# Decoder layer: self-attention, context convolution with normalisation, and gated two-layer experts

A Trainium2 kernel in raw Bass, and a series of changes to it. Each change is traced through the code, then its result is given.

The layer runs as three phases, `attention`, `convolution` and `experts`, which pass results through DRAM tensors and an SBUF tensor of logits. In `convolution` each of the 32 heads moves through a software pipeline whose stages `early`, `front`, `split`, `conv`, `tail`, `out` and `last` handle different heads in one step. The tensor engine convolves pair products of the context with the taps into two alternating pairs of PSUM banks, `y_bank[0]` and `y_bank[1]`, as float32r high and low parts. The vector engine multiplies those banks by the query into nine 128-column slices of `terms`, which Pool adds, a vector reduction and an accumulating matmul add up. Order between engines within a phase, and between most dependent instructions of one engine, comes from counted semaphores such as `conv_done`, `terms_done` and `half_summed`.

## The inputs

The reference program's inputs, by name, type and shape:

~~~text
x: float32 [16, 256, 512]
ctx_2048: float32 [16, 256, 512]
L0_attn_Wqkv: float32 [1536, 512]
L0_attn_bqkv: float32 [1536]
L0_attn_Wo: float32 [512, 512]
L0_attn_bo: float32 [512]
L0_xattn_ssm_kernel: float32 [32, 512]
L0_xattn_D: float32 [32]
L0_ffn_gate_w: float32 [8, 512]
L0_ffn_w1: float32 [8, 512, 2048]
L0_ffn_b1: float32 [8, 2048]
L0_ffn_w2: float32 [8, 2048, 512]
L0_ffn_b2: float32 [8, 512]
~~~

## The kernel

This version passes the check below. Parts that the changes do not touch are left out, as marked.

~~~python
from contextlib import ExitStack
import concourse.bass as bass
from concourse import mybir
F32 = mybir.dt.float32
F32R = mybir.dt.float32r
BF16 = mybir.dt.bfloat16
I32 = mybir.dt.int32
U32 = mybir.dt.uint32
ALU = mybir.AluOpType
ACT = mybir.ActivationFunctionType
AX = mybir.AxisListType
P = 128
B, T, C = 16, 256, 512
KT = C // P
NT = T // P
NHEAD, HD = 16, 32
GH = P // HD
SCALE = float(HD) ** -0.5
EPS = 1e-5
MAGIC = float(0x5F3759DF)
MASKED = -1.0e30
def view(ap, offset, dims):
    return bass.AP(tensor=ap.tensor, offset=ap.offset + offset, ap=[list(ap.ap[0])] + [list(d) for d in dims])
def ge(eng, sem, count):
    if isinstance(count, int) and count <= 0:
        return
    eng.wait_ge(sem, count)
def wait_apart(eng, sem, count, passed):
    eng.wait_ge(sem, count)
    if not isinstance(count, int):
        eng.sem_inc(passed, 1)
def newton_rsqrt(pool, sem, passed, base, y, v, a):
    n = 0
    for _ in range(3):
        for op in range(4):
# ... lines 36 to 45 left out
            if n < NEWTON:
                wait_apart(pool, sem, base + n, passed)
NEWTON = 12
NEWTON15 = 15
CH, CI = 32, 8
TAPW = C + P
KX = CI * B + 64
PAIR = 576
HALVES = ((0, 320), (320, 576))
POOL_LOW = 2
TERM = 9 * P
CONST_LOADS = 3 + 3 * KT
# ... lines 58 to 71 left out
def attention(nc, x, Wqkv, bqkv, Wo, bo, cos_t, sin_t, ssm_kernel, ssm_D, x_mid, taps_d):
    with ExitStack() as ctx:
        def sb(name, shape, dt=F32):
            return ctx.enter_context(nc.sbuf_tensor(name, shape, dt))
        def sem(name):
            return ctx.enter_context(nc.semaphore(name))
# ... lines 78 to 86 left out
        stats, mean_var = sb("stats", [P, NT, 6]), sb("mean_var", [P, NT, 2])
        var_eps, rstd, newt = sb("var_eps", [P, NT]), sb("rstd", [P, NT]), sb("newt", [P, NT])
        xT_hi, xT_lo = sb("xT_hi", [P, KT, T], F32R), sb("xT_lo", [P, KT, T], F32R)
        q_rot, q_sin = sb("q_rot", [P, 2, 2, T]), sb("q_sin", [P, 2, 2, T])
# ... lines 91 to 100 left out
        psum = [ctx.enter_context(nc.psum_tensor(f"attn_bank{i}", [P, 512], F32)) for i in range(8)]
# ... lines 102 to 124 left out
        def place(g, r):
            return r * 4 + g
# ... lines 127 to 131 left out
        QK_TILES = ((0, 1), (4, 5), (2, 3), (6, 7))
        AFTER_QK = (4, 6, 8, 9)
        ROTATED = (6, 8, 10, 11)
# ... lines 135 to 151 left out
            def body(b0, b1, b2, b3):
                if b3:
                    row3 = sp.snap(b3.n)
                    ge(sp, x_mid_stored, b3.n * 32)
                    sp.dma_start(x_res, x[row3].rearrange("(t p) c -> p t c", p=P)).then_inc(res_loaded, 16)
                if b0:
                    row = sp.snap(b0.n)
                    sp.wait_ge(xt_done, b0.n * 2)
                    sp.dma_start(x_in[:], x[row].rearrange("(t p) c -> p t c", p=P)).then_inc(x_loaded, 16)
                if b1:
                    ge(sp, scores_done, b1.n * 12 - 12)
                    for i in range(4):
                        stack, low, high = (q_stack, 64, (0, 32)) if i % 2 == 0 else (k_stack, 32, (0, 64))
                        g0 = 2 * (i // 2)
                        sp.wait_ge(r_hi_done, b1.n * 4 + (i + 1))
                        sp.wait_ge(r_lo_done, b1.n * 4 + (i + 1))
                        for at, src in ((high[0], r_hi), (high[1], r_hi), (low, r_lo)):
                            dst = stack[b1.parity][at:at + HD].rearrange("d (r g) t -> d r g t", r=GH)[:, :, g0:g0 + 2, :]
                            sp.dma_start(dst.bitcast(F32), src[:, i % 2, :].bitcast(F32)).then_inc(stacked[b1.parity][i], 16)
                if b3:
                    for t in range(NT):
                        sp.wait_ge(x_mid_done, b3.n * 2 + (t + 1))
                        sp.dma_start(xm[t * P:(t + 1) * P, row3, :], x_res[:, t, :]).then_inc(x_mid_stored, 16)
# ... lines 175 to 177 left out
        def _(pool):
# ... lines 179 to 182 left out
            pool.wait_ge(zeroed, 2)
            pool.affine_select(out=ident[:], in_=ident[:], compare_op=ALU.not_equal, fill=1.0, base=0,
                               pattern=[[-1, P]], channel_multiplier=1).then_inc(zeroed, 1)
            pool.affine_select(out=mask_b[:], in_=mask_b[:], compare_op=ALU.is_ge, fill=MASKED, base=0,
                               pattern=[[-1, P]], channel_multiplier=1).then_inc(const_built, 1)
            pool.wait_ge(zeroed, 3)
            pool.tensor_copy(ident_b[:], ident[:]).then_inc(const_built, 1)
            def newton(b):
                pool.wait_ge(guess_done, b.n + 1)
                newton_rsqrt(pool, newton_done, pool_passed, b.n * NEWTON, rstd[:], var_eps[:], newt[:])
            newton(Batch(0, 0))
            pool.wait_ge(taps_loaded, 32)
# ... lines 195 to 207 left out
            def body(b0, b1, b2, b3):
                for s in range(12):
                    if s == 3 and b3:
                        pool.wait_ge(res_loaded, b3.n * 16 + 16)
                        bo_both = view(bo_rows[:], 0, [[0, NT], [1, C]])
                        pool.tensor_tensor(x_res, x_res, bo_both, ALU.add).then_inc(res_biased, 1)
                    if s == 2 and b3:
                        scale_y(b3, 3)
                    if s in (5, 8, 11) and b2:
                        scale_y(b2, (s - 5) // 3)
                    if s in AFTER_QK and b1:
                        i = AFTER_QK.index(s)
                        pool.wait_ge(qk_out, b1.n * 4 + (i + 1))
                        pool.wait_ge(sin_done, b1.n * 4 + (i + 1))
                        cos2 = view(cos_s[:], 0, [[0, 2], [1, T]])
                        pool.tensor_tensor(q_rot[:, i % 2], q_rot[:, i % 2], cos2, ALU.mult).then_inc(cos_done, 1)
                        pool.wait_ge(cos_done, b1.n * 4 + (i + 1))
                        pool.tensor_tensor(q_rot[:, i % 2], q_rot[:, i % 2], q_sin[:, i % 2], ALU.add).then_inc(rot_done, 1)
                    if s == 4 and b0:
                        newton(b0)
            schedule(pool, body)
        @block.scalar
        def _(act):
# ... lines 231 to 239 left out
            for w in range(16):
                act.wait_ge(w_turned, w + 1)
                dst, src = weight_dst(wT_hi, woT_hi, psum, w)
                act.activation(dst, src, ACT.Copy).then_inc(w_hi_done, 1)
            act.wait_ge(const_loaded, 16 * CONST_LOADS)
            act.wait_ge(taps_stored, 32)
            def exps(b, u):
# ... lines 247 to 249 left out
                if u % 3 == 0:
                    ge(act, inv_done, b.n * 4 + (g - 3))
                for j, r in enumerate(heads):
                    cols = slice(j * nk, (j + 1) * nk)
                    ins = act.activation(probs[:, u % 2, cols], s_bank[u % 2][:, cols], ACT.Exp,
                                         bias=neg_max[:, u, j:j + 1], scale=SCALE,
                                         accum_out=row_sum[:, qt, 4 * g + r:4 * g + r + 1])
                ins.then_inc(exp_done, 1)
            def p_high(b, u):
                act.wait_ge(pt_done, b.n * 12 + (u + 1))
                ge(act, pv_done, b.n * 12 + (u - 1))
                act.activation(p_hi[:, u % 2, :], t_bank[u % 2][:], ACT.Copy).then_inc(p_hi_done, 1)
            def cross(b, g):
                act.wait_ge(pv_done, b.n * 12 + (3 * g + 3))
                ge(act, ysum_done, b.n * 4 + g)
                src = y_bank[:].rearrange("p (t h w d) -> p t h w d", t=NT, h=GH, w=2)[:, :, :, 1, :]
                act.activation(y_cross[:], src, ACT.Copy).then_inc(cross_out, 1)
            def body(b0, b1, b2, b3):
                for s in range(12):
                    bank = g_bank[(s - 1) % 3]
                    if s in ROTATED and b1:
# ... lines 271 to 276 left out
                        act.activation(r_hi[:, i % 2, :], q_rot[:, i % 2].rearrange("p m t -> p (m t)"),
                                       ACT.Copy).then_inc(r_hi_done, 1)
                    if s in (1, 2) and b1:
                        t = s - 1
                        act.wait_ge(xt_done, b1.n * 2 + (t + 1))
                        ge(act, v_done, b1.n * 2)
                        act.activation(xT_hi[:, :, t * P:(t + 1) * P], bank[:].rearrange("p (k t) -> p k t", k=KT),
                                       ACT.Copy).then_inc(xt_hi_done, 1)
                    if s in AFTER_QK and b1:
                        i = AFTER_QK.index(s)
                        act.wait_ge(qk_done, b1.n * 4 + (i + 1))
                        ge(act, r_lo_done, b1.n * 4 + (i - 1))
                        for m, tile in enumerate(QK_TILES[i]):
                            ins = act.activation(q_rot[:, i % 2, m, :], bank[:, m * T:(m + 1) * T], ACT.Identity,
                                                 bias=bias_qk[:, tile:tile + 1])
                        ins.then_inc(qk_out, 1)
                    if s in (5, 7) and b3:
# ... lines 294 to 296 left out
                        for k in range(KT):
                            ins = act.activation(yT_hi[:, k, t * P:(t + 1) * P], bank[:, k * P:(k + 1) * P],
                                                 ACT.Identity, bias=bias_v[:, k:k + 1])
                        ins.then_inc(yt_hi_done, 1)
                    if s in (3, 10) and b1:
# ... lines 302 to 305 left out
                        act.activation(v_split[b1.parity][:, t, :, 0, :], bank[:].rearrange("p (h d) -> p h d", d=HD),
                                       ACT.Copy).then_inc(v_hi_done, 1)
                    if s == 2 and b3:
                        cross(b3, 3)
# ... lines 310 to 319 left out
        def _(dve):
            def norm_stats(b):
# ... lines 322 to 329 left out
                dve.wait_ge(stats_chain, b.n * 6 + 5)
                dve.tensor_scalar(newt[:].bitcast(I32), var_eps[:].bitcast(I32), 1, None,
                                  ALU.logical_shift_right).then_inc(stats_chain, 1)
                dve.wait_ge(stats_chain, b.n * 6 + 6)
                dve.tensor_scalar(rstd[:].bitcast(I32), newt[:].bitcast(I32), -1.0, MAGIC,
                                  ALU.mult, ALU.add).then_inc(guess_done, 1)
            def norm_apply(b):
                dve.wait_ge(newton_done, b.n * NEWTON + NEWTON)
                for t in range(NT):
                    dve.tensor_scalar(x_in[:, t, :], x_in[:, t, :], mean_var[:, t, 0:1], rstd[:, t:t + 1],
                                      ALU.subtract, ALU.mult).then_inc(xn_done, 1)
            norm_stats(Batch(0, 0))
# ... lines 342 to 432 left out
        def _(pe):
            def split_product(out, lhs, rhs, first, last):
                pe.matmul(out, lhs[0], rhs[0], start=first, stop=False)
                pe.matmul(out, lhs[0], rhs[1], start=False, stop=False)
                return pe.matmul(out, lhs[1], rhs[0], start=False, stop=last)
# ... lines 438 to 447 left out
            def scores(b, u):
                g, qt, heads, nk = unit(u)
                ge(pe, exp_done, b.n * 12 + (u - 1))
                if u % 6 == 0:
                    for i in (u // 3, u // 3 + 1):
                        pe.wait_ge(stacked[b.parity][i], b.k * 48 + 48)
                for j, r in enumerate(heads):
                    h = place(g, r)
                    out = s_bank[u % 2]
# ... lines 457 to 466 left out
            def values(b, u):
# ... lines 468 to 474 left out
                nb = nk // P
                for j, r in enumerate(heads):
                    col = (qt * GH + r) * 2 * HD
                    for k in range(nb):
# ... lines 479 to 491 left out
            def project_qk(b, i, bank):
                for m, tile in enumerate(QK_TILES[i]):
                    for k in range(KT):
                        cols = slice(tile * P, (tile + 1) * P)
                        ins = split_product(bank[:, m * T:(m + 1) * T], (wT_hi[:, k, cols], wT_lo[:, k, cols]),
                                            (xT_hi[:, k, :], xT_lo[:, k, :]), k == 0, k == KT - 1)
                ins.then_inc(qk_done, 1)
            def project_rows(lhs, rhs, cols, rcols, bank, done):
                for k in range(KT):
                    ins = split_product(bank[:], (lhs[0][:, k, cols], lhs[1][:, k, cols]),
                                        (rhs[0][:, k, rcols], rhs[1][:, k, rcols]), k == 0, k == KT - 1)
                ins.then_inc(done, 1)
            def general(s, b1, b3):
                bank = g_bank[s % 3]
# ... lines 506 to 553 left out
            def body(b0, b1, b2, b3):
                for s in range(12):
                    if b2:
                        scores(b2, s)
                    if s == 0 and b3:
                        turn_probs(b3, 11)
                    if s >= 1 and b2:
                        turn_probs(b2, s - 1)
                    general(s, b1, b3)
                    if s <= 1 and b3:
                        values(b3, s + 10)
                    if s >= 2 and b2:
                        values(b2, s - 2)
# ... lines 567 to 573 left out
def rotary_tables():
# ... lines 575 to 581 left out
    return np.cos(angle).T[freq].copy(), np.sin(angle).T[freq] * sign
def backwards(rows):
    return view(rows, P - 1, [[P, KT], [-1, P]])
class Head:
    def __init__(self, k, parity):
# ... lines 587 to 592 left out
    def head(self, d):
        if isinstance(self.n, int) and not 0 <= self.n + d < CH:
            return None
        return Head(self.k + (self.parity + d) // 2, (self.parity + d) % 2)
# ... lines 597 to 606 left out
def split_product(pe, out, lhs, rhs, first, last):
    pe.matmul(out, lhs[0], rhs[0], start=first, stop=False)
    pe.matmul(out, lhs[0], rhs[1], start=False, stop=False)
    return pe.matmul(out, lhs[1], rhs[0], start=False, stop=last)
def convolution(nc, x_mid, ctx_in, taps_d, gate_w, logits, x_out, zT_d):
    with ExitStack() as ctx:
        def sb(name, shape, dt=F32):
            return ctx.enter_context(nc.sbuf_tensor(name, shape, dt))
        def sem(name):
            return ctx.enter_context(nc.semaphore(name))
# ... lines 617 to 627 left out
        terms = [sb(f"terms{i}", [P, KT, TERM]) for i in range(2)]
        acc = sb("acc", [P, KT, P])
        zT_hi, zT_lo = sb("zT_hi", [P, KT, P], F32R), sb("zT_lo", [P, KT, P], F32R)
        stats, mean_var = sb("conv_stats", [P, 2, 6]), sb("conv_mean_var", [P, 2, 2])
        var_eps, rstd, newt = sb("conv_var_eps", [P, 2]), sb("conv_rstd", [P, 2]), sb("conv_newt", [P, 2])
        minus_mean, shift = sb("minus_mean", [P, 2]), sb("shift", [P, 2])
        half_var, three_halves = sb("half_var", [P, 2]), sb("three_halves", [P, 1])
        psum = [ctx.enter_context(nc.psum_tensor(f"conv_bank{i}", [P, 512], F32)) for i in range(8)]
# ... lines 636 to 644 left out
        S = {nm: sem("conv_" + nm) for nm in names}
# ... lines 646 to 652 left out
            def body(step):
                early, front, split, tail, out = (step.head(d) for d in (3, 2, 1, -1, -2))
                if tail:
                    h = sp.snap(tail.n)
                    ge(sp, S["out_done"], tail.n)
                    sp.dma_start(res_rows[:], mid_v[bass.ds(h * P, P), :]).then_inc(S["res_loaded"], 16)
                if split:
                    h = sp.snap(split.n)
                    ge(sp, S["conv_done"], split.n * 4 - 4)
                    for w, dst in ((0, taps_hi), (1, taps_lo)):
                        band = taps_d[w, h, :]
                        band = bass.AP(tensor=band.tensor, offset=band.offset, ap=[[1, P], [1, C]])
                        sp.dma_start(dst[split.parity][:].bitcast(F32), band).then_inc(taps_loaded[split.parity], 16)
                if early:
                    h = sp.snap(early.n)
                    ge(sp, S["ctx_turned"], early.n)
                    src = ctx_in[:, bass.ds(h * CI, CI), :].rearrange("b i c -> i b c")
                    sp.dma_start(ctx_rows[:], src).then_inc(S["ctx_loaded"], 16)
                if front:
                    h = sp.snap(front.n)
                    ge(sp, S["mid_normed"], front.n)
                    sp.dma_start(mid_rows[:], mid_v[bass.ds(h * P, P), :]).then_inc(S["mid_loaded"], 16)
                if tail:
                    h = sp.snap(tail.n)
                    sp.wait_ge(S["out_done"], tail.n + 1)
                    sp.dma_start(x_out[h], out_rows[:]).then_inc(S["out_stored"], 16)
                if out:
                    h = sp.snap(out.n)
                    sp.wait_ge(S["z_lo_done"], out.n + 1)
                    sp.dma_start(zT_d[0, h], zT_hi[:].bitcast(F32)).then_inc(S["z_stored"], 16)
                    sp.dma_start(zT_d[1, h], zT_lo[:].bitcast(F32)).then_inc(S["z_stored"], 16)
            conv_schedule(body)(sp)
            sp.wait_ge(S["out_stored"], 16 * CH)
            sp.wait_ge(S["z_stored"], 32 * CH)
        @block.gpsimd
        def _(pool):
            pool.memset(ident[:], 0.0).then_inc(S["zeroed"], 1)
            pool.wait_ge(S["zeroed"], 1)
            pool.affine_select(out=ident[:], in_=ident[:], compare_op=ALU.not_equal, fill=1.0, base=0,
                               pattern=[[-1, P]], channel_multiplier=1).then_inc(S["const_built"], 1)
            def body(step):
                front, split, tail = (step.head(d) for d in (2, 1, -1))
                if split:
                    pool.wait_ge(S["kv_hi_done"], split.n + 1)
                    pool.tensor_tensor(kv_lo[split.parity][:, 0:POOL_LOW], pairs[split.parity][:, 0:POOL_LOW],
                                       kv_hi[split.parity][:, 0:POOL_LOW].bitcast(F32),
                                       ALU.subtract).then_inc(S["kv_lo0_done"], 1)
                if tail:
                    pool.wait_ge(S["terms_done"], tail.n * 4 + 4)
                    t = terms[tail.parity]
                    for j, (a, b) in enumerate(((5, 4), (7, 6), (5, 7))):
                        if j == 2:
                            pool.wait_ge(S["half_summed"], tail.n * 3 + 2)
                        pool.tensor_tensor(t[:, :, a * P:(a + 1) * P], t[:, :, a * P:(a + 1) * P],
                                           t[:, :, b * P:(b + 1) * P], ALU.add).then_inc(S["half_summed"], 1)
                if front:
                    pool.wait_ge(S["kT_out"], front.n * 2 + 2)
                    ge(pool, S["kv_lo0_done"], front.n - 1)
                    ge(pool, S["kv_lo_done"], front.n - 1)
                    k, p = kT[:], pairs[front.parity][:]
                    row = [KX, KT]
                    pool.tensor_tensor(view(p, 0, [[PAIR, KT], [P, 2], [1, P]]), view(k, 0, [row, [0, 2], [1, P]]),
                                       view(k, 0, [row, [B, 2], [1, P]]), ALU.mult).then_inc(S["pairs_done"], 1)
                    pool.tensor_tensor(view(p, 320, [[PAIR, KT], [P, 2], [1, P]]), view(k, 0, [row, [0, 2], [1, P]]),
                                       view(k, 2 * B, [row, [B, 2], [1, P]]), ALU.mult).then_inc(S["pairs_done"], 1)
                    pool.tensor_tensor(view(p, 256, [[PAIR, KT], [1, 64]]), view(k, 0, [row, [1, 64]]),
                                       view(k, 64, [row, [1, 64]]), ALU.mult).then_inc(S["pairs_done"], 1)
            conv_schedule(body)(pool)
        @block.scalar
        def _(act):
            def newton(step):
                done, base = S["newton_done"], (step.n + 1) * NEWTON15
                act.wait_ge(S["guess_done"], step.n + 2)
                act.activation(newt[:], rstd[:], ACT.Square).then_inc(done, 1)
                for i in range(3):
                    act.wait_ge(done, base + 5 * i + 1)
                    for w in range(2):
                        act.activation(newt[:, w:w + 1], newt[:, w:w + 1], ACT.Identity, bias=three_halves[:],
                                       scale=half_var[:, w:w + 1]).then_inc(done, 1)
                    act.wait_ge(done, base + 5 * i + 3)
                    for w in range(2):
                        act.activation(rstd[:, w:w + 1], rstd[:, w:w + 1], ACT.Identity, scale=newt[:, w:w + 1]).then_inc(done, 1)
                    act.wait_ge(done, base + 5 * i + 5)
                    if i < 2:
                        act.activation(newt[:], rstd[:], ACT.Square).then_inc(done, 1)
                for w in range(2):
                    ins = act.activation(shift[:, w:w + 1], minus_mean[:, w:w + 1], ACT.Identity, scale=rstd[:, w:w + 1])
                ins.then_inc(S["shift_done"], 1)
            def norm_apply(step, w, out, rows, done):
                act.wait_ge(S["shift_done"], step.n + 2)
                act.activation(out, rows, ACT.Identity, bias=shift[:, w:w + 1], scale=rstd[:, w:w + 1]).then_inc(done, 1)
            def body(step):
                front, split, out, last = (step.head(d) for d in (2, 1, -2, -3))
                if split:
                    act.wait_ge(S["pairs_done"], split.n * 3 + 3)
                    ge(act, S["conv_done"], split.n * 4 - 4)
                    act.activation(kv_hi[split.parity][:], pairs[split.parity][:], ACT.Copy).then_inc(S["kv_hi_done"], 1)
                if front:
                    act.wait_ge(S["ctx_turned"], front.n + 1)
                    ge(act, S["pairs_done"], front.n * 3)
                    src = kT_bank[:].rearrange("p (k t) -> p k t", k=KT)
                    act.activation(kT[:, :, 0:P], src, ACT.Copy).then_inc(S["kT_out"], 1)
                    act.activation(kT[:, :, P:KX], src[:, :, 0:64], ACT.Copy).then_inc(S["kT_out"], 1)
                if split or out:
                    newton(step)
                if last:
                    at = last.n if isinstance(last.n, int) else act.snap(last.n)
                    act.wait_ge(S["logits_done"], last.n + 1)
                    act.activation(logits[:, bass.ds(at * CI, CI)], logit_bank[:, 0:CI], ACT.Copy).then_inc(S["logits_out"], 1)
                if out:
                    ge(act, S["z_turned"], out.n)
                    norm_apply(step, 1, z_rows[:], out_rows[:], S["out_normed"])
                if split:
                    ge(act, S["mid_turned"], split.n)
                    norm_apply(step, 0, backwards(q_rows[:]), mid_rows[:].rearrange("p (k c) -> p k c", k=KT), S["mid_normed"])
                if out:
                    act.wait_ge(S["z_turned"], out.n + 1)
                    ge(act, S["z_stored"], out.n * 32)
                    ge(act, S["logits_done"], out.n)
                    act.activation(zT_hi[:], z_bank[:].rearrange("p (k t) -> p k t", k=KT), ACT.Copy).then_inc(S["z_hi_done"], 1)
                if split:
                    act.wait_ge(S["mid_turned"], split.n + 1)
                    ge(act, S["terms_done"], split.n * 4 - 4)
                    src = qT_bank[:].rearrange("p (k t) -> p k t", k=KT)
                    q = qT[split.parity]
                    act.activation(q[:, :, 0:P], src, ACT.Copy).then_inc(S["qT_out"], 1)
                    act.activation(q[:, :, P:KX], src[:, :, 0:64], ACT.Copy).then_inc(S["qT_out"], 1)
            conv_schedule(body)(act)
        @block.vector
        def _(dve):
# ... lines 783 to 793 left out
            dve.wait_ge(S["terms_zeroed"], 4)
            def norm_stats(h, w, rows):
                dve.bn_stats(stats[:, w, :], rows).then_inc(stats_chain[w], 1)
            def norm_mean_var(h, w):
                wait_apart(dve, stats_chain[w], h.n * 2 + 1, S["dve_passed"])
                dve.bn_aggr(mean_var[:, w, :], stats[:, w, :]).then_inc(stats_chain[w], 1)
            def guess(step, n):
                chain, base = S["guess_chain"], step.n * 4 + 8
                front, split, tail, out = (step.head(d) for d in (2, 1, -1, -2))
                if n == 0:
                    if split:
                        dve.wait_ge(S["mid_normed"], split.n + 1)
                    if out:
                        dve.wait_ge(S["out_normed"], out.n + 1)
                    if front:
                        dve.wait_ge(stats_chain[0], front.n * 2 + 2)
                    if tail:
                        dve.wait_ge(stats_chain[1], tail.n * 2 + 2)
                    dve.tensor_scalar(var_eps[:], mean_var[:, :, 1], EPS, None, ALU.add).then_inc(chain, 1)
                    dve.tensor_scalar(minus_mean[:], mean_var[:, :, 0], -1.0, None, ALU.mult).then_inc(chain, 1)
                    dve.tensor_scalar(half_var[:], mean_var[:, :, 1], EPS, -0.5, ALU.add, ALU.mult).then_inc(chain, 1)
                elif n == 1:
                    dve.wait_ge(chain, base + 3)
                    dve.tensor_scalar(newt[:].bitcast(I32), var_eps[:].bitcast(I32), 1, None,
                                      ALU.logical_shift_right).then_inc(chain, 1)
                else:
                    dve.wait_ge(chain, base + 4)
                    dve.tensor_scalar(rstd[:].bitcast(I32), newt[:].bitcast(I32), -1.0, MAGIC,
                                      ALU.mult, ALU.add).then_inc(S["guess_done"], 1)
            def products(h, lb):
                ya, yb = y_bank[lb % 2]
                q, t = qT[h.parity][:, lb, :], terms[h.parity][:, lb, :]
                a, b = ya[:], yb[:]
                if lb == 0:
                    dve.wait_ge(S["qT_out"], h.n * 2 + 2)
                    ge(dve, S["acc_turned"], h.n - 1)
                dve.wait_ge(S["conv_done"], h.n * 4 + (lb + 1))
                two = [[P, 2], [1, P]]
                for out, y, m in (
                    (view(t, 0, [[P + B, 2], [1, P]]), view(a, 0, two), view(q, 0, [[0, 2], [1, P]])),
                    (view(t, 2 * (P + B), [[P + B, 2], [1, P]]), view(b, 0, two), view(q, 0, [[0, 2], [1, P]])),
                    (view(t, 5 * P, [[1, P]]), view(a, P, [[1, P]]), view(q, B, [[1, P]])),
                    (view(t, 6 * P, two), view(b, 0, two), view(q, 2 * B, [[B, 2], [1, P]])),
                    (view(t, 4 * P + 64, [[4 * P - 64, 2], [1, 64]]), view(a, 2 * P, [[0, 2], [1, 64]]), view(q, 0, [[64, 2], [1, 64]])),
                ):
                    ins = dve.tensor_tensor(out, y, m, ALU.mult)
                ins.then_inc(S["terms_done"], 1)
            def body(step):
                front, split, conv, tail, out = (step.head(d) for d in (2, 1, 0, -1, -2))
                if conv:
                    products(conv, 1)
                if tail:
                    dve.wait_ge(S["terms_done"], tail.n * 4 + 4)
                    ge(dve, S["acc_turned"], tail.n)
                    rows = view(terms[tail.parity][:], 0, [[TERM, KT], [1, P], [P, 4]])
                    dve.tensor_reduce(acc[:], rows, AX.X, ALU.add).then_inc(S["acc_done"], 1)
                if conv:
                    products(conv, 2)
                if split:
                    dve.wait_ge(S["kv_hi_done"], split.n + 1)
                    dve.tensor_tensor(kv_lo[split.parity][:, POOL_LOW:KT], pairs[split.parity][:, POOL_LOW:KT],
                                      kv_hi[split.parity][:, POOL_LOW:KT].bitcast(F32),
                                      ALU.subtract).then_inc(S["kv_lo_done"], 1)
                if conv:
                    products(conv, 3)
                if front:
                    dve.wait_ge(S["mid_loaded"], front.n * 16 + 16)
                    norm_stats(front, 0, mid_rows[:])
                if tail:
                    dve.wait_ge(S["acc_turned"], tail.n + 1)
                    dve.wait_ge(S["res_loaded"], tail.n * 16 + 16)
                    ge(dve, S["out_stored"], tail.n * 16)
                    ge(dve, S["out_normed"], tail.n)
                    rows, res = (t[:].rearrange("p (k c) -> p k c", k=KT) for t in (out_rows, res_rows))
                    dve.tensor_tensor(rows, backwards(out_bank[:]), res, ALU.add).then_inc(S["out_done"], 1)
                if front:
                    norm_mean_var(front, 0)
                if tail:
                    dve.wait_ge(S["out_done"], tail.n + 1)
                    norm_stats(tail, 1, out_rows[:])
                if out:
                    dve.wait_ge(S["z_hi_done"], out.n + 1)
                    dve.tensor_tensor(zT_lo[:], z_bank[:].rearrange("p (k t) -> p k t", k=KT), zT_hi[:].bitcast(F32),
                                      ALU.subtract).then_inc(S["z_lo_done"], 1)
                if tail:
                    norm_mean_var(tail, 1)
                if split:
                    products(split, 0)
                if front or tail:
                    guess(step, 0)
                if front or tail:
                    guess(step, 1)
                    guess(step, 2)
            conv_schedule(body)(dve)
        @block.tensor
        def _(pe):
            pe.wait_ge(S["gate_loaded"], 16)
            pe.wait_ge(S["const_built"], 1)
            for k in range(KT):
                ins = pe.transpose(z_bank[:, k * CI:(k + 1) * CI], gate_rows[:, k * P:(k + 1) * P], ident[0:CI, 0:CI])
            ins.then_inc(S["gate_turned"], 1)
            def turn(bank, rows, done):
                for k in range(KT):
                    ins = pe.transpose(bank[:, k * P:(k + 1) * P], rows[:, k * P:(k + 1) * P], ident[:])
                ins.then_inc(done, 1)
            def convolve(h, lb):
                if lb == 0:
                    pe.wait_ge(S["kv_lo0_done"], h.n + 1)
                    pe.wait_ge(S["kv_lo_done"], h.n + 1)
                    pe.wait_ge(taps_loaded[h.parity], h.k * 32 + 32)
                ge(pe, S["terms_done"], h.n * 4 + (lb - 1))
                for mb in range(lb + 1):
                    r = slice(C - (lb - mb + 1) * P, C - (lb - mb) * P)
                    hi, lo = taps_hi[h.parity][:, r], taps_lo[h.parity][:, r]
                    for bank, (c0, c1) in zip(y_bank[lb % 2], HALVES):
                        ins = split_product(pe, bank[:, 0:c1 - c0], (hi, lo),
                                            (kv_hi[h.parity][:, mb, c0:c1], kv_lo[h.parity][:, mb, c0:c1]),
                                            mb == 0, mb == lb)
                ins.then_inc(S["conv_done"], 1)
            def body(step):
                front, split, conv, tail, out, last = (step.head(d) for d in (2, 1, 0, -1, -2, -3))
                if conv:
                    convolve(conv, 1)
                if front:
                    pe.wait_ge(S["ctx_loaded"], front.n * 16 + 16)
                    ge(pe, S["kT_out"], front.n * 2)
                    turn(kT_bank, ctx_rows, S["ctx_turned"])
                if last:
                    pe.wait_ge(S["z_lo_done"], last.n + 1)
                    for k in range(KT):
                        ins = split_product(pe, logit_bank[:, 0:CI], (zT_hi[:, k, :], zT_lo[:, k, :]),
                                            (gateT_hi[:, k, :], gateT_lo[:, k, :]), k == 0, k == KT - 1)
                    ins.then_inc(S["logits_done"], 1)
                if conv:
                    convolve(conv, 2)
                if conv:
                    convolve(conv, 3)
                if tail:
                    pe.wait_ge(S["half_summed"], tail.n * 3 + 3)
                    pe.wait_ge(S["acc_done"], tail.n + 1)
                    ge(pe, S["out_done"], tail.n)
                    for k in range(KT):
                        t = terms[tail.parity][:, k]
                        for n, rows in enumerate((t[:, 8 * P:9 * P], t[:, 5 * P:6 * P], acc[:, k])):
                            ins = pe.matmul(out_bank[:, k * P:(k + 1) * P], rows, ident[:], start=(n == 0), stop=(n == 2))
                    ins.then_inc(S["acc_turned"], 1)
                if out:
                    if isinstance(out.n, int) and out.n == 0:
                        pe.wait_ge(S["gate_split"], 2)
                    pe.wait_ge(S["out_normed"], out.n + 1)
                    ge(pe, S["logits_out"], out.n)
                    turn(z_bank, z_rows, S["z_turned"])
                if split:
                    pe.wait_ge(S["mid_normed"], split.n + 1)
                    ge(pe, S["qT_out"], split.n * 2)
                    turn(qT_bank, q_rows, S["mid_turned"])
                if split:
                    convolve(split, 0)
            conv_schedule(body)(pe)
E = 8
F = 2048
FT = F // P
BLOCKS = B * T // 512
TB = 4
def experts(nc, logits, x_d, zT_d, w1, b1, w2, b2, out):
    with ExitStack() as ctx:
        def sb(name, shape, dt=F32):
            return ctx.enter_context(nc.sbuf_tensor(name, shape, dt))
        def sem(name):
            return ctx.enter_context(nc.semaphore("moe_" + name))
# ... lines 964 to 977 left out
        psum = [ctx.enter_context(nc.psum_tensor(f"moe_bank{i}", [P, 512], F32)) for i in range(8)]
# ... lines 979 to 1001 left out
        def _(sp):
# ... lines 1003 to 1042 left out
            stage(0)
            for n, e in enumerate(expert):
                sp.dma_start(b1_rows[:, n, :], b1[e, :].rearrange("(j p) -> j p", p=P)).then_inc(b1_loaded, 16)
                sp.dma_start(b2_rows[:, n, :], b2[e, :].partition_broadcast(P)).then_inc(b2_loaded, 16)
# ... lines 1047 to 1061 left out
        def _(pool):
            pool.memset(ident[:], 0.0).then_inc(const_built, 1)
            pool.wait_ge(const_built, 1)
            pool.affine_select(out=ident[:], in_=ident[:], compare_op=ALU.not_equal, fill=1.0, base=0,
                               pattern=[[-1, FT]], channel_multiplier=1).then_inc(const_built, 1)
            pool.wait_ge(routed, 4)
# ... lines 1068 to 1087 left out
        def _(act):
# ... lines 1089 to 1091 left out
            def high_weights(j):
                act.wait_ge(w_staged0[j % 2], 32 * (j // 2 + 1))
                act.activation(w1_hi[:, j], w1_stage[:, j % 2], ACT.Copy).then_inc(w_high0, 1)
                act.activation(w2_hi[:, j], w2_stage[:, j % 2], ACT.Copy).then_inc(w_high0, 1)
            high_weights(0)
            high_weights(1)
            act.wait_ge(b1_out, 1)
            def body(e, k, parity):
                it = k * 2 + parity
                for j in range(FT):
                    if isinstance(it, int) and it == 0 and j + 2 < FT:
                        high_weights(j + 2)
                    act.wait_ge(h_done, it * FT + (j + 1))
                    act.wait_ge(h_low, it * FT + (j + 1))
                    act.activation(hid[:, j % 2, :], h_bank[j % 4][:], ACT.Gelu_apprx_tanh,
                                   bias=b1_cols[:, e, j:j + 1]).then_inc(h_bank_free, 1)
                    act.wait_ge(h_bank_free, it * FT + (j + 1 + 4))
                    act.wait_ge(y_part, it * FT + (j + 1))
                    act.activation(h_hi[:, j % 2, :], hid[:, j % 2, :], ACT.Copy).then_inc(h_high, 1)
            rounds(act, body)
        @block.vector
        def _(dve):
# ... lines 1114 to 1150 left out
            def low_weights(j):
                for n, (hi, lo, stage) in enumerate(((w1_hi, w1_lo, w1_stage), (w2_hi, w2_lo, w2_stage))):
                    dve.wait_ge(w_high0, 2 * j + n + 1)
                    ins = dve.tensor_tensor(lo[:, j], stage[:, j % 2], hi[:, j].bitcast(F32), ALU.subtract)
# ... lines 1155 to 1158 left out
            def body(e, k, parity):
                it = k * 2 + parity
                for j in range(FT):
                    if isinstance(it, int) and it == 0 and j + 2 < FT:
                        low_weights(j + 2)
                    dve.wait_ge(h_high, it * FT + (j + 1))
                    dve.wait_ge(y_part, it * FT + (j + 1))
                    dve.tensor_tensor(h_lo[:, j % 2, :], hid[:, j % 2, :], h_hi[:, j % 2, :].bitcast(F32),
                                      ALU.subtract).then_inc(h_low, 1)
                    if j == 3:
                        at = dve.snap(it * TB)
                        dve.tensor_copy(share_now[:], share[:].rearrange("p n t -> p (n t)")[:, bass.ds(at, TB)]).then_inc(share_out, 1)
                    if j == 4:
                        dve.wait_ge(x_loaded[parity], k * 16 + 16)
                        dve.wait_ge(share_out, it + 1)
                        for t in range(TB):
                            dve.scalar_tensor_tensor(out=x_rows[parity][:, t, :], in0=b2_rows[:, e, :], scalar=share_now[:, t:t + 1],
                                                     in1=x_rows[parity][:, t, :], op0=ALU.mult, op1=ALU.add).then_inc(x_biased, 1)
                for t in range(TB):
                    if t < TB - 1:
                        dve.wait_ge(y_done, it * (TB - 1) + (t + 1))
                    else:
                        dve.wait_ge(y_part, it * FT + (FT + 2))
                    dve.wait_ge(x_biased, it * TB + (t + 1))
                    dve.scalar_tensor_tensor(out=x_rows[parity][:, t, :], in0=y_bank[t][:], scalar=share_now[:, t:t + 1],
                                             in1=x_rows[parity][:, t, :], op0=ALU.mult, op1=ALU.add).then_inc(y_out, 1)
            rounds(dve, body)
        @block.tensor
        def _(pe):
# ... lines 1188 to 1198 left out
            with pe.Fori(0, 2) as e, pe.Fori(0, 4) as b:
                for parity in range(2):
# ... lines 1201 to 1209 left out
                    def output(j):
                        pe.wait_ge(h_low, it * FT + (j + 1 + 2))
                        for t in range(TB):
                            if j == 0:
                                pe.wait_ge(y_out, it * TB + (t + 1))
                            rows = slice(t * P, (t + 1) * P)
                            ins = split_product(pe, y_bank[t][:], (h_hi[:, j % 2, rows], h_lo[:, j % 2, rows]),
                                                (w2_hi[:, j, :], w2_lo[:, j, :]), j == 0, j == FT - 1)
                            if j == FT - 1 and t < TB - 1:
# ... lines 1219 to 1226 left out
ROUTED_EXP = 13
_INS = {"x": "x", "ctx": "ctx_2048", "wqkv": "L0_attn_Wqkv", "bqkv": "L0_attn_bqkv", "wo": "L0_attn_Wo", "bo": "L0_attn_bo",
        "taps": "L0_xattn_ssm_kernel", "D": "L0_xattn_D", "gate": "L0_ffn_gate_w", "w1": "L0_ffn_w1", "b1": "L0_ffn_b1",
        "w2": "L0_ffn_w2", "b2": "L0_ffn_b2"}
def decoder_layer(nc, a, out):
    x_mid = nc.dram_tensor("x_mid", (T, B, C), F32, kind="Internal").ap()
    taps_d = nc.dram_tensor("taps_d", (2, CH, TAPW), F32, kind="Internal").ap()
    x_d = nc.dram_tensor("x_d", (CH, P, C), F32, kind="Internal").ap()
    zT_d = nc.dram_tensor("zT_d", (2, CH, P, KT, P), F32, kind="Internal").ap()
    attention(nc, a["x"], a["wqkv"], a["bqkv"], a["wo"], a["bo"], a["cos"], a["sin"], a["taps"], a["D"], x_mid, taps_d)
    with nc.sbuf_tensor("logits", [P, CH * CI], F32) as logits:
        convolution(nc, x_mid, a["ctx"], taps_d, a["gate"], logits, x_d, zT_d)
        experts(nc, logits, x_d, zT_d, a["w1"], a["b1"], a["w2"], a["b2"], out)
def kernel(**inputs):
# ... lines 1241 to 1248 left out
    for name, value in given.items():
        arrays[f"in_{name}"] = np.ascontiguousarray(value)
        args[name] = nc.dram_tensor(f"in_{name}", arrays[f"in_{name}"].shape, F32, kind="ExternalInput").ap()
    out = nc.dram_tensor("out_0", (B, T, C), F32, kind="ExternalOutput").ap()
# ... lines 1253 to 1255 left out
~~~

## The check

Each version is built for the chip and then run in the instruction-level simulator with its race detector on. The run must end, and the outputs must be finite and agree with the reference within bounds. A version can fail by a data race (a PSUM bank conflict among them), a semaphore race, a deadlock, NaN or inf, wrong values, a read of memory that it has not written, or a refusal by the build. The simulator fills memory that was never written with NaN and refuses most reads of bytes that still belong to an earlier tile.

## Change 1, to the kernel above

~~~diff
--- before.py
+++ after.py
@@ -877,8 +877,6 @@
                                       ALU.subtract).then_inc(S["z_lo_done"], 1)
                 if tail:
                     norm_mean_var(tail, 1)
-                if split:
-                    products(split, 0)
                 if front or tail:
                     guess(step, 0)
                 if front or tail:
@@ -918,6 +916,8 @@
                     pe.wait_ge(S["ctx_loaded"], front.n * 16 + 16)
                     ge(pe, S["kT_out"], front.n * 2)
                     turn(kT_bank, ctx_rows, S["ctx_turned"])
+                if conv:
+                    convolve(conv, 2)
                 if last:
                     pe.wait_ge(S["z_lo_done"], last.n + 1)
                     for k in range(KT):
~~~

The change removes `products(split, 0)` from the vector engine's `body` and adds a `convolve(conv, 2)` ahead of the logits product, with the later `convolve(conv, 2)` kept. Two things are to be checked: whether `conv_done` counts one finished block for each increment that `products` waits on, and whether `terms_done` reaches every count that `convolve` and the tail's consumers wait for.

Each `convolve` call posts one `conv_done`. A head now has blocks 0, 1, 2, 2 and 3, five increments, so the count runs ahead from the repeated block 2 on; for head 0, counts 1 and 2 still mean blocks 0 and 1.

`products` now runs three times per head. In the step with `conv` head 2, `terms_done` is 3 + 3 + 1 = 7 when the vector engine's own tail wait asks for 8, and that engine alone raises it. This would be a deadlock, but two steps after what follows.

`products` waits for `qT_out` only under `if lb == 0`, and no call now passes 0. For head 0, `products(conv, 1)` waits for `conv_done` 2 and reads `qT[0]`. The tensor engine posts `mid_turned`, then runs blocks 0 and 1 waiting on `kv_lo0_done`, `kv_lo_done` and `taps_loaded`; its `ge(pe, S["qT_out"], split.n * 2)` is 0 and skipped. The scalar engine starts its copy into `qT[0]` only after `mid_turned`, so `conv_done` can reach 2 during it. The read of `qT[0]` is a data race.

Verdict: it fails with a data race.

Result: the version failed with a data race.

~~~text
RaceCondition: Single-core race (core 0)
READ(qT0) without proper synchronization with prior op WRITE(qT0) which is Activation instruction #1207, but this READ is only synchronized with Activation instructions through #1206.
Prior Instruction I-8379 : ACT Activation wait:S[conv_mid_turned]>=1 out=[dt.float32@qT0_set:[[768, 128], [192, 4], [1, 128]]] in=[dt.float32@conv_bank5_set:[[512, 128], [1, 512]], 0, 1, 0] func=ActivationFunctionType.Copy  update:S[conv_qT_out]++1
Current Instruction I-9067 : DVE TensorTensor wait:S[conv_conv_done]>=2 out=[dt.float32@terms0_set+1152:[[4608, 128], [144, 2], [1, 128]]] in=[dt.float32@conv_bank2_set:[[512, 128], [1, 256]], dt.float32@qT0_set+192:[[768, 128], [0, 2], [1, 128]]] op=AluOpType.mult 
~~~

## Change 2, to the kernel above

~~~diff
--- before.py
+++ after.py
@@ -700,7 +700,7 @@
                 if tail:
                     pool.wait_ge(S["terms_done"], tail.n * 4 + 4)
                     t = terms[tail.parity]
-                    for j, (a, b) in enumerate(((5, 4), (7, 6), (5, 7))):
+                    for j, (a, b) in enumerate(((4, 5), (6, 7), (4, 6))):
                         if j == 2:
                             pool.wait_ge(S["half_summed"], tail.n * 3 + 2)
                         pool.tensor_tensor(t[:, :, a * P:(a + 1) * P], t[:, :, a * P:(a + 1) * P],
@@ -841,6 +841,7 @@
             def body(step):
                 front, split, conv, tail, out = (step.head(d) for d in (2, 1, 0, -1, -2))
                 if conv:
+                    products(conv, 0)
                     products(conv, 1)
                 if tail:
                     dve.wait_ge(S["terms_done"], tail.n * 4 + 4)
@@ -877,8 +878,6 @@
                                       ALU.subtract).then_inc(S["z_lo_done"], 1)
                 if tail:
                     norm_mean_var(tail, 1)
-                if split:
-                    products(split, 0)
                 if front or tail:
                     guess(step, 0)
                 if front or tail:
@@ -918,14 +917,14 @@
                     pe.wait_ge(S["ctx_loaded"], front.n * 16 + 16)
                     ge(pe, S["kT_out"], front.n * 2)
                     turn(kT_bank, ctx_rows, S["ctx_turned"])
+                if conv:
+                    convolve(conv, 2)
                 if last:
                     pe.wait_ge(S["z_lo_done"], last.n + 1)
                     for k in range(KT):
                         ins = split_product(pe, logit_bank[:, 0:CI], (zT_hi[:, k, :], zT_lo[:, k, :]),
                                             (gateT_hi[:, k, :], gateT_lo[:, k, :]), k == 0, k == KT - 1)
                     ins.then_inc(S["logits_done"], 1)
-                if conv:
-                    convolve(conv, 2)
                 if conv:
                     convolve(conv, 3)
                 if tail:
@@ -934,7 +933,7 @@
                     ge(pe, S["out_done"], tail.n)
                     for k in range(KT):
                         t = terms[tail.parity][:, k]
-                        for n, rows in enumerate((t[:, 8 * P:9 * P], t[:, 5 * P:6 * P], acc[:, k])):
+                        for n, rows in enumerate((t[:, 8 * P:9 * P], t[:, 4 * P:5 * P], acc[:, k])):
                             ins = pe.matmul(out_bank[:, k * P:(k + 1) * P], rows, ident[:], start=(n == 0), stop=(n == 2))
                     ins.then_inc(S["acc_turned"], 1)
                 if out:
~~~

The change gathers the Pool half-sums into slice 4 of `terms`, where the output matmul now reads them, moves block 0's `products` to the next step's start, and moves `convolve(conv, 2)` before the logits product. Two things are to be checked: whether slice 4's columns that `products` leaves unwritten are zero for each head's sum, and whether every `terms_done` wait is met in the new order.

In each 1152-column row of `terms`, the stride `P + B` = 144 puts the first four products at 0–127, 144–271, 288–415 and 432–559. Slices 5, 6 and 7 are written whole, and the last product fills 576–639 and 1024–1087. Slice 4 is 512–639, so `products` never writes 560–575. The wait on `terms_zeroed` stands once, ahead of the loop.

Pool's pairs `(4, 5)` and `(4, 6)` now write all 128 columns of slice 4. After head 0, columns 560–575 of `terms[0]` hold the sum of slices 5, 6 and 7. Head 2 uses the same buffer, finds that remainder and adds its own; by head 30 sixteen heads are piled up there. The output matmul reads slice 4, so these columns are wrong from head 2 on.

The `terms_done` waits are met. Each head has four calls, and `convolve(conv, 2)` asks for 4n + 1 from `products(conv, 0)`, whose own needs, `conv_done` 4n + 1, `qT_out` 2n + 2 and `acc_turned` n − 1, come from the previous step. The run ends, with wrong values.

Verdict: it gives wrong values.

Result: the version gave wrong values.

~~~text
output 0 (16, 256, 512): relative error 7.038e-01 (under 2e-2 is asked for); farthest at (10, 227, 428): 967.4474487304688 for -20.711280822753906
~~~

## Change 3, to the kernel above

~~~diff
--- before.py
+++ after.py
@@ -934,7 +934,7 @@
                     ge(pe, S["out_done"], tail.n)
                     for k in range(KT):
                         t = terms[tail.parity][:, k]
-                        for n, rows in enumerate((t[:, 8 * P:9 * P], t[:, 5 * P:6 * P], acc[:, k])):
+                        for n, rows in enumerate((t[:, 8 * P:9 * P], t[:, 4 * P:5 * P], acc[:, k])):
                             ins = pe.matmul(out_bank[:, k * P:(k + 1) * P], rows, ident[:], start=(n == 0), stop=(n == 2))
                     ins.then_inc(S["acc_turned"], 1)
                 if out:
~~~

The change makes the tensor engine's accumulation into `out_bank` read slice 4 of `terms` in place of slice 5. Two things are to be checked: whether the three operands `t[:, 8 * P:9 * P]`, `t[:, 4 * P:5 * P]` and `acc` together cover every slice of `terms` exactly once, and whether the waits on `half_summed` and `acc_done` order that read after the last write of slice 4.

Pool's pairs are `((5, 4), (7, 6), (5, 7))`, and the first slice of each pair is the destination. Slice 5 ends as 4 + 5 + 6 + 7, while slice 4 keeps only its own products. `acc` reduces four slices a step `P` apart from column 0, which are slices 0 to 3. The three matmuls into `out_bank` now add slice 8, slice 4 and `acc`: slices 0 to 4 and 8, six of nine.

Slices 5, 6 and 7 reach no operand. They hold live terms: `view(t, 5 * P, [[1, P]])` receives `a` times the query shifted by `B`, and `view(t, 6 * P, two)` receives `b` times the query shifted by `2 * B` and `3 * B`. All four blocks of all 32 heads lose them.

The order holds. Pool and the reduction both wait for `terms_done` `tail.n * 4 + 4`, so `half_summed` at `tail.n * 3 + 3` and `acc_done` at `tail.n + 1` follow the last write of slice 4. The buffer's next `products` waits for `acc_turned`. Nothing races; the sum is incomplete and the values are wrong.

Verdict: it gives wrong values.

Result: the version gave wrong values.

~~~text
output 0 (16, 256, 512): relative error 5.906e-01 (under 2e-2 is asked for); farthest at (10, 19, 428): -11.336021423339844 for 631.4016723632812
~~~

## Change 4, to the kernel above

~~~diff
--- before.py
+++ after.py
@@ -731,12 +731,12 @@
                                        scale=half_var[:, w:w + 1]).then_inc(done, 1)
                     act.wait_ge(done, base + 5 * i + 3)
                     for w in range(2):
-                        act.activation(rstd[:, w:w + 1], rstd[:, w:w + 1], ACT.Identity, scale=newt[:, w:w + 1]).then_inc(done, 1)
+                        act.activation(rstd[:, w:w + 1], rstd[:, w:w + 1], ACT.Copy, scale=newt[:, w:w + 1]).then_inc(done, 1)
                     act.wait_ge(done, base + 5 * i + 5)
                     if i < 2:
                         act.activation(newt[:], rstd[:], ACT.Square).then_inc(done, 1)
                 for w in range(2):
-                    ins = act.activation(shift[:, w:w + 1], minus_mean[:, w:w + 1], ACT.Identity, scale=rstd[:, w:w + 1])
+                    ins = act.activation(shift[:, w:w + 1], minus_mean[:, w:w + 1], ACT.Copy, scale=rstd[:, w:w + 1])
                 ins.then_inc(S["shift_done"], 1)
             def norm_apply(step, w, out, rows, done):
                 act.wait_ge(S["shift_done"], step.n + 2)
~~~

The change replaces `ACT.Identity` with `ACT.Copy` in the scalar engine's `newton`, for the `rstd` update and for the computation of `shift`, with the same `scale` operands. Two things are to be checked: whether `ACT.Copy` accepts `newt[:, w:w + 1]` as a per-partition scale and multiplies `rstd` by it, and whether `shift` holds `minus_mean` times `rstd` when `norm_apply` passes its `shift_done` wait.

Both edited calls pass a `scale` column and no bias, before and after the edit. The Trainium skill, "ScalarE activation tables: per-element evaluation and per-set limits", puts the multiplication by scale ahead of the table and says that per-partition scale pointers work whichever table is read. `ACT.Copy` therefore returns `rstd` times `newt`, where the untouched `ACT.Identity` call left `newt` as 1.5 − 0.5 · (variance + `EPS`) · `rstd`². Increments per step stay 1 + 3 · 4 + 2 = 15 = `NEWTON15`, so `base + 5 * i + 3` follows both columns of `newt` and `base + 5 * i + 5` both of `rstd`.

The last such wait, `base + 15`, precedes the `shift` calls, so they read the final `rstd`. `minus_mean` is one of three writes counted before `chain` reaches `base + 3`, ahead of the `guess_done` that `newton` waits for. The two `shift` calls issue on a strict FIFO queue and the second carries the increment. `newton` first runs at step −1, so step n brings `shift_done` to n + 2, the count `norm_apply` asks for. Values and orders both hold.

Verdict: it passes the check.

Result: the version passed the check.

## Change 5, to the kernel above

~~~diff
--- before.py
+++ after.py
@@ -817,7 +817,7 @@
                     dve.tensor_scalar(newt[:].bitcast(I32), var_eps[:].bitcast(I32), 1, None,
                                       ALU.logical_shift_right).then_inc(chain, 1)
                 else:
-                    dve.wait_ge(chain, base + 4)
+                    dve.wait_ge(chain, base + 3)
                     dve.tensor_scalar(rstd[:].bitcast(I32), newt[:].bitcast(I32), -1.0, MAGIC,
                                       ALU.mult, ALU.add).then_inc(S["guess_done"], 1)
             def products(h, lb):
@@ -841,6 +841,7 @@
             def body(step):
                 front, split, conv, tail, out = (step.head(d) for d in (2, 1, 0, -1, -2))
                 if conv:
+                    products(conv, 0)
                     products(conv, 1)
                 if tail:
                     dve.wait_ge(S["terms_done"], tail.n * 4 + 4)
~~~

The change lowers the wait before the `rstd` guess from `base + 4` to `base + 3` on `guess_chain`, and adds `products(conv, 0)` before `products(conv, 1)` with `products(split, 0)` kept. Two things are to be checked: whether the shifted bits in `newt` are complete before the `rstd` instruction reads them, and whether `terms_done` rises by exactly four per head, as its waiters assume.

`guess(step, 0)` issues three instructions that bring `chain` to `base + 3`. `guess(step, 1)` waits for `base + 3`, writes `newt`, and on completion brings the count to `base + 4`. `guess(step, 2)` reads `newt` to form `rstd`, and its wait is now `base + 3`, the count that already stood when the shift was allowed to start. The wait therefore says nothing about the write of `newt`.

Both instructions are on the vector engine, but the Trainium skill, "VectorE: DVE Perf Modes", states that a read after a write on that engine is not made safe by the drain between instructions, and names a semaphore among the remedies. The first `guess` belongs to the step whose `front` head is 0, where `step.n` is −2 and `base` is 0: both waits ask for 3, and the read of `newt` races with its write.

At the other place, `products` runs for blocks 0, 0, 1, 2 and 3, so `terms_done` rises by five per head instead of four. That fault needs a `conv` head, which first exists at step 0, two steps later. The race on `newt` is met first.

Verdict: it fails with a data race.

Result: the version failed with a data race.

~~~text
RaceCondition: Single-core race (core 0)
READ(conv_newt) without proper synchronization with prior op WRITE(conv_newt) which is DVE instruction #1294, but this READ is only synchronized with DVE instructions through #1293.
Prior Instruction I-9048 : DVE TensorScalarPtr wait:S[conv_guess_chain]>=3 out=[dt.int32@conv_newt_set:[[2, 128], [1, 2]]] in=[dt.int32@conv_var_eps_set:[[2, 128], [1, 2]], 1] op0=AluOpType.logical_shift_right reverse0=False op1=AluOpType.bypass reverse1=False apply_transpose=False is_tensor_scalar_addr=False is_scalar_tensor_tensor=False is_tensor_tensor_scan=False negate_second_output=False  update:S[conv_guess_chain]++1
[cut]
~~~
